# Re-ordering of the expert stage at the end of a step: router-score matmuls on the tensor engine and the second modulation on the scalar engine

A Trainium2 kernel in raw Bass, reviewed for correctness before it was run.

## The reference

~~~python
import numpy as np
import jax
import jax.numpy as jnp
def _softmax(x, axis=-1):
    return jax.nn.softmax(x, axis=axis)
def _gelu(x):
    return jax.nn.gelu(x, approximate=True)
def _silu(x):
    return jax.nn.silu(x)
def _sigmoid(x):
    return jax.nn.sigmoid(x)
def _layernorm(x, axis=-1, eps=1e-05):
    m = jnp.mean(x, axis=axis, keepdims=True)
    v = jnp.var(x, axis=axis, keepdims=True)
    return (x - m) / jnp.sqrt(v + eps)
def _scatter_add(tgt, idx, src, axis=0):
    return tgt.at[idx].add(src)
def _segment_sum(src, seg, n):
    return jax.ops.segment_sum(src, seg, n)
kernel_name = 'mk_adaln_d1_jaxref_r8_b8add2'
def setup_inputs(seed: int=0):
    np.random.seed(seed)
    _w = jnp.asarray
    def _L0_attn_setup():
        import jax, jax.numpy as jnp
        import numpy as np
        B, T, D, N, R = (2, 256, 128, 16, 64)
        key = jax.random.key(seed)
        ks = jax.random.split(key, 8)
        sc = 0.02
        return {'x': jax.random.normal(ks[0], (B, T, D), jnp.float32), 'W_in': jax.random.normal(ks[1], (2 * D, D), jnp.float32) * sc, 'conv_w': jax.random.normal(ks[2], (D, 3), jnp.float32) * sc, 'W_x': jax.random.normal(ks[3], (R + 2 * N, D), jnp.float32) * sc, 'W_dt': jax.random.normal(ks[4], (D, R), jnp.float32) * sc, 'b_dt': jnp.ones((D,), jnp.float32), 'A_log': jnp.full((D, N), -2.0, jnp.float32), 'D_param': jnp.ones((D,), jnp.float32), 'W_C': jax.random.normal(ks[5], (D, N), jnp.float32) * sc, 'W_out': jax.random.normal(ks[6], (D, D), jnp.float32) * sc}
    _L0_attn_in = _L0_attn_setup()
    def _L0_ffn_setup():
        import jax, jax.numpy as jnp
        import numpy as np
        D_MODEL = 128
        HIDDEN = 512
        N_ROUTING = 2
        key = jax.random.key(seed)
        ks = jax.random.split(key, 10)
        s = 0.02
        x = jax.random.normal(ks[0], (4, 512, D_MODEL), dtype=jnp.float32)
        gate_w = jax.random.normal(ks[1], (N_ROUTING, D_MODEL), dtype=jnp.float32) * s
        w1 = jax.random.normal(ks[2], (N_ROUTING, D_MODEL, HIDDEN), dtype=jnp.float32) * s
        b1 = jax.random.normal(ks[3], (N_ROUTING, HIDDEN), dtype=jnp.float32) * s
        w2 = jax.random.normal(ks[4], (N_ROUTING, HIDDEN, D_MODEL), dtype=jnp.float32) * s
        b2 = jax.random.normal(ks[5], (N_ROUTING, D_MODEL), dtype=jnp.float32) * s
        sw1 = jax.random.normal(ks[6], (D_MODEL, HIDDEN), dtype=jnp.float32) * s
        sb1 = jax.random.normal(ks[7], (HIDDEN,), dtype=jnp.float32) * s
        sw2 = jax.random.normal(ks[8], (HIDDEN, D_MODEL), dtype=jnp.float32) * s
        sb2 = jax.random.normal(ks[9], (D_MODEL,), dtype=jnp.float32) * s
        return {'x': x, 'gate_w': gate_w, 'w1': w1, 'b1': b1, 'w2': w2, 'b2': b2, 'sw1': sw1, 'sb1': sb1, 'sw2': sw2, 'sb2': sb2}
    _L0_ffn_in = _L0_ffn_setup()
    _L0_c = _w((lambda *s: np.random.randn(*s).astype(np.float32) * 0.05)(8, 128))
    _L0_wmod = _w((lambda *s: np.random.randn(*s).astype(np.float32) * 0.05)(128, 6 * 128) * 128 ** (-0.5))
    _d = {'L0_attn_x': _L0_attn_in['x'], 'L0_attn_W_in': _L0_attn_in['W_in'], 'L0_attn_conv_w': _L0_attn_in['conv_w'], 'L0_attn_W_x': _L0_attn_in['W_x'], 'L0_attn_W_dt': _L0_attn_in['W_dt'], 'L0_attn_b_dt': _L0_attn_in['b_dt'], 'L0_attn_A_log': _L0_attn_in['A_log'], 'L0_attn_D_param': _L0_attn_in['D_param'], 'L0_attn_W_C': _L0_attn_in['W_C'], 'L0_attn_W_out': _L0_attn_in['W_out'], 'L0_ffn_gate_w': _L0_ffn_in['gate_w'], 'L0_ffn_w1': _L0_ffn_in['w1'], 'L0_ffn_b1': _L0_ffn_in['b1'], 'L0_ffn_w2': _L0_ffn_in['w2'], 'L0_ffn_b2': _L0_ffn_in['b2'], 'L0_ffn_sw1': _L0_ffn_in['sw1'], 'L0_ffn_sb1': _L0_ffn_in['sb1'], 'L0_ffn_sw2': _L0_ffn_in['sw2'], 'L0_ffn_sb2': _L0_ffn_in['sb2'], 'L0_c': _L0_c, 'L0_wmod': _L0_wmod}
    _x0 = _d['L0_attn_x']
    _d['L0_attn_x'] = jax.random.normal(jax.random.fold_in(jax.random.key(seed), 1), (8, 512, 128), dtype=_x0.dtype)
    del _x0
    return _d
def reference(L0_attn_x, L0_attn_W_in, L0_attn_conv_w, L0_attn_W_x, L0_attn_W_dt, L0_attn_b_dt, L0_attn_A_log, L0_attn_D_param, L0_attn_W_C, L0_attn_W_out, L0_ffn_gate_w, L0_ffn_w1, L0_ffn_b1, L0_ffn_w2, L0_ffn_b2, L0_ffn_sw1, L0_ffn_sb1, L0_ffn_sw2, L0_ffn_sb2, L0_c, L0_wmod):
    def _L0_attn_ref(x, W_in, conv_w, W_x, W_dt, b_dt, A_log, D_param, W_C, W_out):
        import jax, jax.numpy as jnp
        import numpy as np
        B, T, D, N, R = (2, 256, 128, 16, 64)
        xz = jnp.einsum('btd,ed->bte', x, W_in)
        xc, z = jnp.split(xz, 2, axis=-1)
        xp = jnp.pad(xc, ((0, 0), (1, 1), (0, 0)))
        xconv = xp[:, :-2] * conv_w[:, 0] + xp[:, 1:-1] * conv_w[:, 1] + xp[:, 2:] * conv_w[:, 2]
        xs = jax.nn.silu(xconv)
        x_dbl = jnp.einsum('btd,ed->bte', xs, W_x)
        dt_param = x_dbl[..., :R]
        Bp = x_dbl[..., R:R + N]
        Cp = x_dbl[..., R + N:]
        dt = jax.nn.softplus(dt_param @ W_dt.T + b_dt) + 1e-05
        A_disc = jnp.exp(-jnp.exp(A_log)[None, None] * dt[..., None])
        Bx = Bp[:, :, None, :] * dt[..., None] * xs[..., None]
        C = Cp @ W_C.T
        def step(s, inp):
            A_t, Bx_t = inp
            s = A_t * s + Bx_t
            return (s, s.sum(-1))
        s0 = jnp.zeros((x.shape[0], D, N), x.dtype)
        _, ssum = jax.lax.scan(step, s0, (A_disc.transpose(1, 0, 2, 3), Bx.transpose(1, 0, 2, 3)))
        ssum = ssum.transpose(1, 0, 2)
        y = C * ssum + D_param * xs
        return jnp.einsum('btd,ed->bte', y, W_out) * jax.nn.silu(z)
    def _L0_ffn_ref(x, gate_w, w1, b1, w2, b2, sw1, sb1, sw2, sb2):
        import jax, jax.numpy as jnp
        import numpy as np
        D_MODEL = 128
        HIDDEN = 512
        N_ROUTING = 2
        B, S, D = x.shape
        xf = x.reshape(-1, D)
        gate_scores = xf @ gate_w.T
        gate_probs = jax.nn.softmax(gate_scores, axis=-1)
        top1 = jnp.argmax(gate_probs, axis=-1)
        one_hot = jax.nn.one_hot(top1, N_ROUTING, dtype=xf.dtype)
        masked = xf[None, :, :] * one_hot.T[:, :, None]
        h = jax.nn.relu(jnp.einsum('end,edh->enh', masked, w1) + b1[:, None, :])
        expert_out = jnp.einsum('enh,ehd->end', h, w2) + b2[:, None, :]
        routing_output = expert_out.sum(axis=0)
        shared = jax.nn.relu(xf @ sw1 + sb1) @ sw2 + sb2
        return (routing_output + shared).reshape(B, S, D)
    x = L0_attn_x
    mod = (_silu(L0_c) @ L0_wmod).reshape(L0_c.shape[0], 6, 1, -1)
    sa, ca, ga, sb, cb, gb = (mod[:, 0], mod[:, 1], mod[:, 2], mod[:, 3], mod[:, 4], mod[:, 5])
    ga = (2 * (ga >= 0) - 1) * jnp.maximum(jnp.abs(ga), 0.25)
    gb = (2 * (gb >= 0) - 1) * jnp.maximum(jnp.abs(gb), 0.25)
    h = _layernorm(x, axis=-1) * (1 + ca) + sa
    x = x + ga * _L0_attn_ref(h, L0_attn_W_in, L0_attn_conv_w, L0_attn_W_x, L0_attn_W_dt, L0_attn_b_dt, L0_attn_A_log, L0_attn_D_param, L0_attn_W_C, L0_attn_W_out)
    h = _layernorm(x, axis=-1) * (1 + cb) + sb
    x = x + gb * _L0_ffn_ref(h, L0_ffn_gate_w, L0_ffn_w1, L0_ffn_b1, L0_ffn_w2, L0_ffn_b2, L0_ffn_sw1, L0_ffn_sb1, L0_ffn_sw2, L0_ffn_sb2)
    return x
_drawn_inputs = setup_inputs
def setup_inputs(seed=0):
    import zlib
    import numpy as np
    out = dict(_drawn_inputs(seed))
    spreads = {'L0_attn_b_dt': (1.0, 0.2), 'L0_attn_A_log': (-2.0, 0.6), 'L0_attn_D_param': (1.0, 0.6)}
    factors = {'L0_attn_W_in': 8.0,
     'L0_attn_conv_w': 8.0,
     'L0_attn_W_x': 8.0,
     'L0_attn_W_C': 8.0,
     'L0_attn_W_out': 8.0,
     'L0_ffn_gate_w': 4.449,
     'L0_ffn_w1': 3.794,
     'L0_ffn_b1': 8.0,
     'L0_ffn_w2': 3.107,
     'L0_ffn_b2': 7.428,
     'L0_ffn_sw1': 3.837,
     'L0_ffn_sb1': 8.0,
     'L0_ffn_sw2': 3.105,
     'L0_ffn_sb2': 8.0}
    for name, (base, spread) in spreads.items():
        noise = np.random.default_rng([zlib.crc32(name.encode()), seed]).standard_normal(out[name].shape)
        drawn = base * np.exp(spread * noise) if base else spread * noise
        out[name] = jnp.asarray(drawn.astype(out[name].dtype))
    for name, factor in factors.items():
        out[name] = (out[name] * factor).astype(out[name].dtype)
    return out
~~~

## The kernel before

This version passed the check below.

Parts that the change does not touch are left out, as marked.

~~~python
from contextlib import ExitStack
import numpy as np
import concourse.bass as bass
from concourse import mybir
FP32 = mybir.dt.float32
FP32R = mybir.dt.float32r
BF16 = mybir.dt.bfloat16
ALU = mybir.AluOpType
ACT = mybir.ActivationFunctionType
AX = mybir.AxisListType.X
BATCH, T, D = 8, 512, 128
STATES, RANK, HIDDEN, EXPERTS = 16, 64, 512, 2
NETS = EXPERTS + 1
CHUNKS = T // 128
HCH = HIDDEN // 128
TILES = NETS * HCH
PER_UNIT = 2
UNITS = STATES // PER_UNIT
ADDS = UNITS - 1
HALF = 32
LN_EPS, DT_EPS, GATE_FLOOR = 1e-5, 1e-5, 0.25
RING = 4
G_RING = 3
COLS = {}
_at = 0
for _name, _n in (("conv", 3), ("b_dt", 1), ("a_log", STATES), ("d", 1), ("b1", TILES), ("b2", NETS),
                  ("c", BATCH), ("gate", EXPERTS)):
    COLS[_name] = (_at, _at + _n)
    _at += _n
N_COLS = _at
SLOT_TILES = [[2], [3, 4], [5], [6, 7], [8], [9, 10], [11], [0, 1]]
MASK_AFTER = SLOT_TILES[0][-1]
assert MASK_AFTER < HCH - 1 and sorted(sum(SLOT_TILES, [])) == list(range(TILES))
MISC_ORDER = [("c", -1), ("o", -1), ("dt", 1), ("x2t", -1), ("b", 1), ("xn2t", -1), ("gate", -1)]
def adaln_kernel(nc, x, xT, cols, wsq, wmod, wlow, w1, w2, sel, ident, outT):
    ctx = ExitStack()
    with ctx:
        def sb(name, shape, dt=FP32):
            return ctx.enter_context(nc.sbuf_tensor(name, shape, dt))
        def sem(name):
            return ctx.enter_context(nc.semaphore(name))
# ... lines 42 to 45 left out
        w1_sb = sb("w1_sb", [128, NETS, HIDDEN])
        w2_sb = sb("w2_sb", [128, NETS, HCH, D])
        sel_in = sb("sel_in", [128, STATES])
        ident_sb = sb("ident_sb", [128, 128])
# ... lines 50 to 57 left out
        c_silu = sb("c_silu", [128, BATCH])
        mod = sb("mod", [128, 6, BATCH])
        g_sign = sb("g_sign", [128, 2, BATCH])
        g_size = sb("g_size", [128, 2, BATCH])
        ones_col = sb("ones_col", [128, 1])
        half_neg = sb("half_neg", [128, BATCH * CHUNKS])
        eps_row = sb("eps_row", [128, CHUNKS])
        def col(name, i=0, n=1):
            return cols_sb[:, COLS[name][0] + i:COLS[name][0] + i + n]
        w_xc, w_z = wsq_sb[:, 0:D], wsq_sb[:, D:2 * D]
# ... lines 68 to 100 left out
        b_shift = sb("b_shift", [128, CHUNKS])
        h2 = sb("h2", [128, NETS, T])
        g_max = sb("g_max", [128, CHUNKS])
        g_sub = sb("g_sub", [128, CHUNKS, EXPERTS])
        g_exp = sb("g_exp", [128, CHUNKS, EXPERTS])
        g_den = sb("g_den", [128, CHUNKS])
        g_inv = sb("g_inv", [128, CHUNKS])
        g_prob = sb("g_prob", [128, CHUNKS, EXPERTS])
        g_first = sb("g_first", [128, CHUNKS], BF16)
        g_ring = sb("g_ring", [128, G_RING, T])
        net_sb = sb("net_sb", [128, T])
        out_sb = sb("out_sb", [128, T])
        bank = ctx.enter_context(nc.psum_tensor("bank", [128, 8, 512], FP32))
        misc = bank[:, 7, :]
        net_out = bank[:, 6, :]
        ld_cols, ld_wsq, ld_wmod, ld_wlow = sem("ld_cols"), sem("ld_wsq"), sem("ld_wmod"), sem("ld_wlow")
# ... lines 117 to 135 left out
        b_var_done, b_rstd_done, b_norm_done = sem("b_var_done"), sem("b_rstd_done"), sem("b_norm_done")
        xn2t_mm, h2_done = sem("xn2t_mm"), sem("h2_done")
        gate_mm, gate_dve, gate_exp = sem("gate_mm"), sem("gate_dve"), sem("gate_exp")
        mask_mm, first_done, second_done = sem("mask_mm"), sem("first_done"), sem("second_done")
        net_scaled = sem("net_scaled")
        hid_mm, hid_done, net_mm = sem("hid_mm"), sem("hid_done"), sem("net_mm")
        out_done, stored = sem("out_done"), sem("stored")
        MISC_FREED = {"b": (b_lo, 1, 1), "gate": (gate_dve, 6, 2), "c": (cs_done, 1, 1), "o": (attn_done, 1, 1),
                      "dt": (dt_act, 3, 1), "x2t": (x2_tok_done, 1, 1),
                      "xn2t": (h2_done, 1, 1)}
        def seq(tile, b):
            return tile[:, bass.ds(b * T, T)]
        def settled(eng):
            eng.wait_ge(consts_set, 4)
        def hidden_bank(parity, t):
# ... lines 151 to 158 left out
        def stages(i):
            if not isinstance(i, int):
                return dict.fromkeys(("prepare", "scan", "mix", "experts"), True)
            return {n: 0 <= i + o < BATCH for n, o in
                    (("prepare", 1), ("scan", 0), ("mix", -1), ("experts", -2))}
        FIRST_LOOPED, END_LOOPED = 3, BATCH - 1
        GROUPS = [(0, 1), (1, 2), (2, 4), (4, 6), (6, 8)]
# ... lines 166 to 176 left out
        def _(sp):
# ... lines 178 to 187 left out
            with sp.Fori(0, BATCH) as b:
                sp.wait_ge(out_done, b + 1)
                sp.dma_start(outT[:, bass.ds(b * T, T)], out_sb[:]).then_inc(stored, 16)
            sp.wait_ge(stored, 16 * BATCH)
        @block.tensor
        def _(pe):
            pe.wait_ge(ld_wmod, 16)
            pe.wait_ge(cond_done, 1)
            for m in range(6):
                last = nc.tensor.matmul(bank[:, 2, m * BATCH:(m + 1) * BATCH], wmod_sb[:, m * D:(m + 1) * D], c_silu[:],
                                        start=True, stop=True)
            last.then_inc(mod_mm, 1)
            def transposes(b, par, normalised, count):
                pe.wait_ge(normalised, count)
                if not isinstance(b, int) or b >= 2:
                    pe.wait_ge(a_h_done, b - 1)
                for c in range(CHUNKS):
                    last = nc.tensor.transpose(bank[:, 4 + par, c * 128:(c + 1) * 128], x_norm[:, par, c], ident_sb[:])
                last.then_inc(a_xt_done, 1)
            def project(b, par):
                pe.wait_ge(a_h_done, b + 1)
                if not isinstance(b, int) or b >= 2:
                    pe.wait_ge(conv_done, 2 * b - 2)
                nc.tensor.matmul(bank[:, 6 + par], w_xc, h1[:, par], start=True, stop=True).then_inc(xc_mm, 1)
                if not isinstance(b, int) or b >= 2:
                    pe.wait_ge(zs_done, b - 1)
                nc.tensor.matmul(bank[:, par], w_z, h1[:, par], start=True, stop=True).then_inc(z_mm, 1)
            pe.wait_ge(ld_ident, 16)
            transposes(0, 0, a_norm_done, CHUNKS)
            pe.wait_ge(ld_wlow, 16)
            nc.tensor.matmul(bank[:, 3, 0:D], wlow_sb[:, 0:D], wlow_sb[:, D:2 * D], start=True, stop=True)
            nc.tensor.matmul(bank[:, 3, D:2 * D], wlow_sb[:, 2 * D:3 * D], wlow_sb[:, 3 * D:4 * D],
                             start=True, stop=True).then_inc(low_mm, 1)
            pe.wait_ge(ld_wsq, 16)
            transposes(1, 1, a_norm_done, 2 * CHUNKS)
# ... lines 223 to 233 left out
            pe.wait_ge(xs_done, 1)
            nc.tensor.matmul(bank[:, 2], w_b, seq(xs_all, 0), start=True, stop=True).then_inc(b_mm, 1)
            nc.tensor.matmul(bank[:, 3], m_dt[:], seq(xs_all, 0), start=True, stop=True).then_inc(dt_mm, 1)
            pair(BATCH // 2 - 2)
            project(BATCH - 1, 1)
# ... lines 239 to 244 left out
            pe.wait_ge(ld_w2, 16)
            def misc_free(user, i):
                names = [n for n, _ in MISC_ORDER]
                at = names.index(user)
                if isinstance(i, int):
                    for n, (name, o) in enumerate(MISC_ORDER):
                        done = min(max(i + o + (n < at), 0), BATCH)
# ... lines 252 to 258 left out
            def step(i, par):
                on = stages(i)
                p, j, f = i + 1, i - 1, i - 2
                def hidden(b, parity, t):
                    if t == 0:
                        pe.wait_ge(h2_done, b + 1)
                    if t == min(HCH, MASK_AFTER + 2):
                        pe.wait_ge(first_done, b + 1)
                    if t == 2 * HCH:
                        pe.wait_ge(second_done, b + 1)
                    n = TILES * b + t - (t != MASK_AFTER + 1)
                    if not isinstance(b, int) or n > 0:
                        pe.wait_ge(hid_done, n)
                    e, m = divmod(t, HCH)
                    nc.tensor.matmul(hidden_bank(parity, t), w1_sb[:, e, m * 128:(m + 1) * 128], h2[:, e],
                                     start=True, stop=True).then_inc(hid_mm, 1)
                def output(b, t):
                    e, m = divmod(t, HCH)
                    if t == 0 and (not isinstance(b, int) or b > 0):
                        pe.wait_ge(net_scaled, b)
                    pe.wait_ge(hid_done, TILES * b + t + 1)
                    nc.tensor.matmul(net_out, w2_sb[:, e, m], g_ring[:, t % G_RING],
                                     start=(t == 0), stop=(t == TILES - 1)).then_inc(net_mm, 1)
                def experts_tiles(b, parity, k):
                    for t in SLOT_TILES[k]:
                        hidden(b, parity, t)
                        if t:
                            output(b, t - 1)
                    if t == TILES - 1:
                        output(b, t)
                for k in range(UNITS):
                    if on["scan"]:
                        if k == 0:
                            pe.wait_ge(b_lo, i + 1)
                        n = UNITS * i + k - 1
                        if not isinstance(i, int) or n > 0:
                            pe.wait_ge(scan_done, n)
                        for s in range(PER_UNIT):
                            last = nc.tensor.matmul(bank[:, PER_UNIT * (k % 2) + s], sel_sb[:, PER_UNIT * k + s],
                                                    b_two[:, par], start=True, stop=True)
                        last.then_inc(b_cast, 1)
                    if k == 1 and on["mix"]:
                        misc_free("c", i)
                        nc.tensor.matmul(misc, m_c[:], seq(xs_all, j), start=True, stop=True).then_inc(c_mm, 1)
                    if k == 2 and on["mix"]:
                        misc_free("o", i)
                        pe.wait_ge(y_done, j + 1)
                        nc.tensor.matmul(misc, w_out, y_sb, start=True, stop=True).then_inc(o_mm, 1)
                    if k == 3 and on["prepare"]:
                        if isinstance(i, int) and i == 0:
                            pe.wait_ge(conv_done, 2 * BATCH)
                            pe.wait_ge(xs_done, BATCH)
                        misc_free("dt", i)
                        nc.tensor.matmul(misc, m_dt[:], seq(xs_all, p), start=True, stop=True).then_inc(dt_mm, 1)
                    if k == 4 and on["mix"]:
                        misc_free("x2t", i)
                        pe.wait_ge(x2_done, j + 1)
                        for c in range(CHUNKS):
                            last = nc.tensor.transpose(misc[:, c * 128:(c + 1) * 128], x2_two[:, 1 - par, c], ident_sb[:])
                        last.then_inc(x2t_mm, 1)
                    if k == 5 and on["prepare"]:
                        misc_free("b", i)
                        nc.tensor.matmul(misc, w_b, seq(xs_all, p), start=True, stop=True).then_inc(b_mm, 1)
                    if k == 6 and on["mix"]:
                        misc_free("xn2t", i)
                        pe.wait_ge(b_norm_done, CHUNKS * j + CHUNKS)
                        for c in range(CHUNKS):
                            last = nc.tensor.transpose(misc[:, c * 128:(c + 1) * 128], x2_norm[:, c], ident_sb[:])
                        last.then_inc(xn2t_mm, 1)
                    if k == 7 and on["mix"]:
                        misc_free("gate", i)
                        for c in range(CHUNKS):
                            last = nc.tensor.matmul(misc[:, EXPERTS * c:EXPERTS * (c + 1)], h2[:, 0, c * 128:(c + 1) * 128],
                                                    col("gate", 0, EXPERTS), start=True, stop=True)
                        last.then_inc(gate_mm, 1)
                    if k < UNITS - 1 and on["experts"]:
                        experts_tiles(f, par, k)
                    if k == 0 and on["experts"]:
                        pe.wait_ge(hid_done, TILES * f + MASK_AFTER)
                        pe.wait_ge(gate_dve, 6 * f + 6)
                        mask = mask_bank(par)
                        for c in range(CHUNKS):
                            last = nc.tensor.matmul(mask[:, c * 128:(c + 1) * 128],
                                                    g_first[:, c:c + 1].to_broadcast([128, 128]), ident_bf[:],
                                                    start=True, stop=True)
                        last.then_inc(mask_mm, 1)
                    if k == UNITS - 1 and on["mix"]:
                        experts_tiles(j, 1 - par, k)
            run_steps(pe, step)
        @block.scalar
        def _(act):
            act.dma_start(cols_sb[:], cols).then_inc(ld_cols, 16)
            act.dma_start(wmod_sb[:], wmod).then_inc(ld_wmod, 16)
            act.dma_start(sel_in[:], sel).then_inc(ld_sel, 16)
            act.wait_ge(ld_cols, 16)
            nc.scalar.activation(c_silu[:], col("c", 0, BATCH), ACT.Silu).then_inc(cond_done, 1)
            act.wait_ge(ld_sel, 16)
            nc.scalar.activation(sel_sb[:], sel_in[:].unsqueeze(2).to_broadcast([128, STATES, 128]), ACT.Copy).then_inc(sel_done, 1)
            def modulate(b, par):
                act.wait_ge(a_xt_done, b + 1)
                if not isinstance(b, int) or b >= 2:
                    act.wait_ge(z_mm, b - 1)
                settled(act)
                nc.scalar.activation(h1[:, par], bank[:, 4 + par], ACT.Identity, bias=mod[:, 0, bass.ds(b, 1)],
                                     scale=mod[:, 1, bass.ds(b, 1)]).then_inc(a_h_done, 1)
            def middle_tap_and_z(b, par):
                act.wait_ge(xc_mm, b + 1)
                if not isinstance(b, int) or b >= 2:
                    act.wait_ge(xs_done, b - 1)
                nc.scalar.activation(conv[:, par], bank[:, 6 + par], ACT.Copy, scale=col("conv", 1)).then_inc(conv_mid, 1)
                act.wait_ge(z_mm, b + 1)
                settled(act)
                nc.scalar.activation(seq(zs_all, b), bank[:, par], ACT.Silu).then_inc(zs_done, 1)
            def silu_conv(b, par):
                act.wait_ge(conv_done, 2 * b + 2)
                settled(act)
                nc.scalar.activation(seq(xs_all, b), conv[:, par], ACT.Silu).then_inc(xs_done, 1)
            def split_b(p, par, projected):
                act.wait_ge(b_mm, p + 1)
                nc.scalar.activation(b_two[:, par], projected, ACT.Copy).then_inc(b_hi, 1)
            def dt_parts(p, projected):
                act.wait_ge(dt_mm, p + 1)
                if not isinstance(p, int) or p > 0:
                    act.wait_ge(dt_done, p)
                nc.scalar.activation(dt_pos[:], projected, ACT.Relu, bias=col("b_dt")).then_inc(dt_relu, 1)
                nc.scalar.activation(dt_abs[:], projected, ACT.Abs, bias=col("b_dt")).then_inc(dt_act, 1)
            def dt_logarithm(p):
                act.wait_ge(dt_act, 3 * p + 1)
                nc.scalar.activation(dt_abs[:], dt_abs[:], ACT.Exp, scale=-1.0).then_inc(dt_act, 1)
                act.wait_ge(dt_act, 3 * p + 2)
                nc.scalar.activation(dt_log[:], dt_abs[:], ACT.Ln, bias=ones_col[:]).then_inc(dt_act, 1)
            def decays(i, k, par):
                if k == 0:
                    act.wait_ge(dt_done, i + 1)
                n = UNITS * i + k - RING + 1
                if not isinstance(i, int) or n > 0:
                    act.wait_ge(scan_done, n)
                for s in range(PER_UNIT):
                    n = PER_UNIT * k + s
                    last = nc.scalar.activation(a_ring[:, k % RING, s, 1:T], dt_two[:, par, 1:T], ACT.Exp,
                                                scale=a_neg[:, n:n + 1])
                last.then_inc(decay_done, 1)
            act.wait_ge(mod_done, 1)
            modulate(0, 0)
            modulate(1, 1)
            middle_tap_and_z(0, 0)
            def pair(q):
                b = 2 * q + 1
                modulate(b + 1, 0)
                middle_tap_and_z(b, 1)
                silu_conv(b - 1, 0)
                modulate(b + 2, 1)
                middle_tap_and_z(b + 1, 0)
                silu_conv(b, 1)
            with act.Fori(0, BATCH // 2 - 2) as q:
                pair(q)
            split_b(0, 0, bank[:, 2])
            pair(BATCH // 2 - 2)
            middle_tap_and_z(BATCH - 1, 1)
            silu_conv(BATCH - 2, 0)
            dt_parts(0, bank[:, 3])
            silu_conv(BATCH - 1, 1)
            nc.scalar.preload_act_table_set("natural_log_exp_and_others")
            dt_logarithm(0)
            nc.scalar.activation(a_pos[:], col("a_log", 0, STATES), ACT.Exp).then_inc(a_exp_done, 1)
            act.wait_ge(a_exp_done, 1)
            nc.scalar.activation(a_neg[:], a_pos[:], ACT.Copy, scale=-1.0).then_inc(a_done, 1)
            act.wait_ge(a_done, 1)
            act.wait_ge(consts_set, 4)
            decays(0, 0, 0)
            def step(i, par):
                on = stages(i)
                p, j, f = i + 1, i - 1, i - 2
                for k in range(UNITS):
                    if k == 7 and on["experts"]:
                        act.wait_ge(net_mm, TILES * f + TILES)
                        if not isinstance(f, int) or f > 0:
                            act.wait_ge(out_done, f)
                        settled(act)
                        nc.scalar.activation(net_sb[:], net_out, ACT.Identity, bias=b2_gb[:, bass.ds(f, 1)],
                                             scale=mod[:, 5, bass.ds(f, 1)]).then_inc(net_scaled, 1)
                    if k == 3 and on["prepare"]:
                        dt_parts(p, misc)
                    if k == 4 and on["mix"]:
                        act.wait_ge(x2t_mm, j + 1)
                        if not isinstance(j, int) or j > 0:
                            act.wait_ge(b_norm_done, CHUNKS * j)
                        nc.scalar.activation(x2_tok.rearrange("p c d -> p (c d)"), misc, ACT.Copy).then_inc(x2_tok_done, 1)
                    if k == 5 and on["prepare"]:
                        split_b(p, 1 - par, misc)
                    if k == 7 and on["mix"]:
                        act.wait_ge(gate_dve, 6 * j + 2)
                        nc.scalar.activation(g_exp[:], g_sub[:], ACT.Exp).then_inc(gate_exp, 1)
                    if on["experts" if k < UNITS - 1 else "mix"]:
                        b, parity = (f, par) if k < UNITS - 1 else (j, 1 - par)
                        for t in SLOT_TILES[k]:
                            act.wait_ge(hid_mm, TILES * b + t + 1)
                            n = TILES * b + t - G_RING + 1
                            if not isinstance(b, int) or n > 0:
                                act.wait_ge(net_mm, n)
                            nc.scalar.activation(g_ring[:, t % G_RING], hidden_bank(parity, t), ACT.Relu,
                                                 bias=col("b1", t)).then_inc(hid_done, 1)
                    if k == 5 and on["mix"]:
                        act.wait_ge(b_rstd_done, 2 * j + 2)
                        for c in range(CHUNKS):
                            nc.scalar.activation(x2_norm[:, c], x2_tok[:, c], ACT.Identity, bias=b_shift[:, c:c + 1],
                                                 scale=b_rstd[:, c:c + 1]).then_inc(b_norm_done, 1)
                    if k == 6 and on["mix"]:
                        act.wait_ge(xn2t_mm, j + 1)
                        if not isinstance(j, int) or j > 0:
                            act.wait_ge(second_done, j)
                            act.wait_ge(hid_mm, TILES * j - TILES + HCH)
                        settled(act)
                        nc.scalar.activation(h2[:, 0], misc, ACT.Identity, bias=mod[:, 3, bass.ds(j, 1)],
                                             scale=mod[:, 4, bass.ds(j, 1)]).then_inc(h2_done, 1)
                    if k == 4 and on["prepare"]:
                        dt_logarithm(p)
                    if k < UNITS - 1 and on["scan"]:
                        decays(i, k + 1, par)
                    if k == UNITS - 1 and on["prepare"]:
                        decays(p, 0, 1 - par)
            run_steps(act, step)
        @block.vector
        def _(dve):
            nc.vector.memset(ones_col[:], 1.0).then_inc(consts_set, 1)
            nc.vector.memset(half_neg[:], -0.5).then_inc(consts_set, 1)
            nc.vector.memset(a_ring[:, :, :, 0:1], 0.0).then_inc(consts_set, 1)
            nc.vector.memset(eps_row[:], LN_EPS).then_inc(consts_set, 1)
            def statistics(n):
                first, end = GROUPS[n]
                dve.wait_ge(ld_x[n], 16)
                for b in range(first, end):
                    for c in range(CHUNKS):
                        last = nc.vector.bn_stats(a_stats[:, CHUNKS * b + c], x_tok[:, b, c])
                last.then_inc(a_stats_done, 1)
                g = slice(CHUNKS * first, CHUNKS * end)
                even, odd = a_stats[:, g, 0:3], a_stats[:, g, 3:6]
                dve.wait_ge(a_stats_done, n + 1)
                nc.vector.tensor_tensor(a_mean[:, g], even[:, :, 1], odd[:, :, 1], ALU.add)
                nc.vector.tensor_tensor(a_diff[:, g], even[:, :, 1], odd[:, :, 1], ALU.subtract)
                nc.vector.tensor_tensor(a_var[:, g], even[:, :, 2], odd[:, :, 2], ALU.add).then_inc(a_sum_done, 1)
                dve.wait_ge(a_sum_done, 3 * n + 1)
                nc.vector.tensor_scalar(a_mean[:, g], a_mean[:, g], 0.5, None, ALU.mult)
                nc.vector.tensor_scalar(a_var[:, g], a_var[:, g], 1.0 / D, LN_EPS, ALU.mult, ALU.add)
                nc.vector.scalar_tensor_tensor(a_diff[:, g], a_diff[:, g], 0.25, a_diff[:, g],
                                               ALU.mult, ALU.mult).then_inc(a_sum_done, 1)
                dve.wait_ge(a_sum_done, 3 * n + 2)
                nc.vector.tensor_tensor(a_var[:, g], a_var[:, g], a_diff[:, g], ALU.add).then_inc(a_sum_done, 1)
            def normalise(b, par):
                if not isinstance(b, int) or b >= 2:
                    dve.wait_ge(a_xt_done, b - 1)
                for c in range(CHUNKS):
                    stat = bass.ds(b * CHUNKS + c, 1)
                    nc.vector.tensor_scalar(x_norm[:, par, c], x_tok[:, bass.ds(b, 1), c], a_mean[:, stat],
                                            a_rstd[:, stat], ALU.subtract, ALU.mult).then_inc(a_norm_done, 1)
            def convolve(b, par):
                xc = bank[:, 6 + par]
                dve.wait_ge(conv_mid, b + 1)
                nc.vector.scalar_tensor_tensor(conv[:, par, 1:T], xc[:, 0:T - 1], col("conv", 0), conv[:, par, 1:T],
                                               ALU.mult, ALU.add).then_inc(conv_done, 1)
                dve.wait_ge(conv_done, 2 * b + 1)
                nc.vector.scalar_tensor_tensor(conv[:, par, 0:T - 1], xc[:, 1:T], col("conv", 2), conv[:, par, 0:T - 1],
                                               ALU.mult, ALU.add).then_inc(conv_done, 1)
            def b_low(p, par, projected):
# ... lines 523 to 535 left out
            mps = bank[:, 2, 0:6 * BATCH].rearrange("p (m b) -> p m b", b=BATCH)
            nc.vector.tensor_copy(mod[:], mps).then_inc(mod_step, 1)
            nc.vector.tensor_tensor(b2_sum[:], col("b2", 0), col("b2", 1), ALU.add).then_inc(mod_step, 1)
            dve.wait_ge(mod_step, 2)
            gates, scales = mod[:, 2:6:3], mod[:, 1:5:3]
            nc.vector.tensor_scalar(scales, scales, 1.0, None, ALU.add).then_inc(mod_step, 1)
            nc.vector.tensor_scalar(g_sign[:], gates, 0.0, 2.0, ALU.is_ge, ALU.mult).then_inc(mod_step, 1)
            nc.vector.tensor_scalar(g_size[:], gates, -1.0, GATE_FLOOR, ALU.mult, ALU.max).then_inc(mod_step, 1)
            nc.vector.tensor_tensor(b2_sum[:], b2_sum[:], col("b2", 2), ALU.add).then_inc(mod_step, 1)
            dve.wait_ge(mod_step, 6)
            nc.vector.tensor_tensor(g_size[:], gates, g_size[:], ALU.max).then_inc(mod_step, 1)
            dve.wait_ge(mod_step, 7)
            nc.vector.scalar_tensor_tensor(gates, g_sign[:], -1.0, g_size[:], ALU.add, ALU.mult).then_inc(mod_step, 1)
            dve.wait_ge(mod_step, 8)
            nc.vector.tensor_scalar(b2_gb[:], mod[:, 5], b2_sum[:], None, ALU.mult).then_inc(mod_done, 1)
            dve.wait_ge(a_rstd_done, 2)
            normalise(1, 1)
# ... lines 553 to 571 left out
            def step(i, par):
                on = stages(i)
                p, j, f = i + 1, i - 1, i - 2
                for k in range(UNITS):
                    pair = bank[:, PER_UNIT * (k % 2):PER_UNIT * (k % 2) + PER_UNIT]
                    if on["scan"]:
# ... lines 578 to 581 left out
                        nc.vector.tensor_tensor(pair, pair, u_rep, ALU.mult).then_inc(bu_done, 1)
                    if k == 1 and on["mix"]:
                        dve.wait_ge(c_mm, j + 1)
                        dve.wait_ge(sum_done, j + 1)
                        nc.vector.tensor_tensor(y_sb, misc, s_sum[:], ALU.mult).then_inc(cs_done, 1)
                        dve.wait_ge(cs_done, j + 1)
                        nc.vector.scalar_tensor_tensor(y_sb, seq(xs_all, j), col("d"), y_sb,
                                                       ALU.mult, ALU.add).then_inc(y_done, 1)
                    if k == 2 and on["mix"]:
                        dve.wait_ge(o_mm, j + 1)
                        nc.vector.scalar_tensor_tensor(attn, misc, mod[:, 2, bass.ds(j, 1)], seq(zs_all, j),
                                                       ALU.mult, ALU.mult).then_inc(attn_done, 1)
                    if k == 5 and on["prepare"]:
                        b_low(p, 1 - par, misc)
                    if k == 4 and on["mix"]:
                        dve.wait_ge(x2_tok_done, j + 1)
                        for c in range(CHUNKS):
# ... lines 599 to 603 left out
                    if k == 5 and on["prepare"]:
                        dt_sum(p, 1 - par)
                    if k == 7 and on["mix"]:
                        scores = misc[:, 0:EXPERTS * CHUNKS].rearrange("p (c e) -> p c e", e=EXPERTS)
                        dve.wait_ge(gate_mm, j + 1)
                        nc.vector.tensor_reduce(g_max[:], scores, AX, ALU.max).then_inc(gate_dve, 1)
                        dve.wait_ge(gate_dve, 6 * j + 1)
                        nc.vector.tensor_tensor(g_sub[:], scores, g_max[:].unsqueeze(2).to_broadcast([128, CHUNKS, EXPERTS]),
                                                ALU.subtract).then_inc(gate_dve, 1)
                    if on["scan"]:
                        dve.wait_ge(bu_done, UNITS * i + k + 1)
                        dve.wait_ge(decay_done, UNITS * i + k + 1)
                        n = units_released(i, k)
                        if not isinstance(i, int) or UNITS * i + k >= RING:
                            dve.wait_ge(units_added, n)
                        nc.vector.tensor_tensor_scan(
# ... lines 620 to 622 left out
                    if k == 0 and on["experts"]:
                        dve.wait_ge(mask_mm, f + 1)
                        nc.vector.tensor_tensor(h2[:, 1], mask_bank(par), h2[:, 0],
                                                ALU.mult).then_inc(first_done, 1)
                    if k == 7 and on["mix"]:
                        dve.wait_ge(gate_exp, j + 1)
                        nc.vector.tensor_reduce(g_den[:], g_exp[:], AX, ALU.add).then_inc(gate_dve, 1)
                        dve.wait_ge(gate_dve, 6 * j + 3)
                        nc.vector.reciprocal(g_inv[:], g_den[:]).then_inc(gate_dve, 1)
                        dve.wait_ge(gate_dve, 6 * j + 4)
                        nc.vector.tensor_tensor(g_prob[:], g_exp[:], g_inv[:].unsqueeze(2).to_broadcast([128, CHUNKS, EXPERTS]),
                                                ALU.mult).then_inc(gate_dve, 1)
                        dve.wait_ge(gate_dve, 6 * j + 5)
# ... lines 636 to 638 left out
        def _(pool):
# ... lines 640 to 645 left out
            def normalise(n):
                b = 2 * n + 3
                tokens = bass.ds(CHUNKS * b, CHUNKS)
                pool.wait_ge(a_xt_done, 2 * n + 2)
                nc.gpsimd.tensor_tensor(x_norm[:, 1], x_tok[:].rearrange("p b c d -> p (b c) d")[:, tokens],
# ... lines 651 to 666 left out
            def step(i, par):
                on = stages(i)
                p, j, f = i + 1, i - 1, i - 2
                for k in range(UNITS):
                    if k == 4 and on["mix"]:
                        pool.wait_ge(b_mv_done, (CHUNKS + 1) * (j + 1))
                        if not isinstance(j, int) or j > 0:
                            pool.wait_ge(b_norm_done, CHUNKS * j)
                        nc.gpsimd.tensor_tensor(b_var[:], b_mv[:, :, 1], eps_row[:], ALU.add)
# ... lines 676 to 679 left out
                        nc.gpsimd.tensor_tensor(b_shift[:], neg_mean[:], b_rstd[:], ALU.mult).then_inc(b_rstd_done, 1)
                    if k == 2 and on["mix"]:
                        pool.wait_ge(attn_done, j + 1)
                        if not isinstance(j, int) or j > 1:
                            pool.wait_ge(out_done, j - 1)
                        nc.gpsimd.tensor_tensor(x2_two[:, 1 - par].rearrange("p c t -> p (c t)"), attn, seq(x_res, j),
                                                ALU.add).then_inc(x2_done, 1)
                    if on["scan"] and k:
                        pool.wait_ge(scan_done, UNITS * i + k + 1)
                        n = ADDS * i + k - 1
                        if not isinstance(i, int) or n > 0:
                            pool.wait_ge(units_added, n)
                        if k == 1 and (not isinstance(i, int) or i > 0):
                            pool.wait_ge(sum_done, i)
                        into = s_ring[:, 0] if k == 1 else s_acc[:]
                        nc.gpsimd.tensor_tensor(s_acc[:], into, s_ring[:, k % RING], ALU.add).then_inc(units_added, 1)
                    if k == 0 and on["experts"]:
                        pool.wait_ge(first_done, f + 1)
                        nc.gpsimd.tensor_tensor(h2[:, 2], h2[:, 0], h2[:, 1], ALU.subtract).then_inc(second_done, 1)
                    if k == 5 and on["prepare"]:
                        make_u(p, 1 - par)
                if on["scan"]:
                    pool.wait_ge(units_added, ADDS * i + ADDS)
                    if not isinstance(i, int) or i > 0:
                        pool.wait_ge(cs_done, i)
                    nc.gpsimd.tensor_tensor(s_sum[:], s_acc[:, 0], s_acc[:, 1], ALU.add).then_inc(sum_done, 1)
                if on["experts"]:
                    pool.wait_ge(net_scaled, f + 1)
                    if not isinstance(f, int) or f > 0:
                        pool.wait_ge(stored, 16 * f)
                    nc.gpsimd.tensor_tensor(out_sb[:], net_sb[:], x2_two[:, par].rearrange("p c t -> p (c t)"),
                                            ALU.add).then_inc(out_done, 1)
            run_steps(pool, step)
def kernel(**inputs):
# ... lines 714 to 732 left out
    arrays = {
        "x": x,
        "xT": x.reshape(BATCH * T, D).T,
        "cols": np.concatenate([g["L0_attn_conv_w"], g["L0_attn_b_dt"][:, None], g["L0_attn_A_log"],
                                g["L0_attn_D_param"][:, None], b1.reshape(TILES, 128).T, b2.T, g["L0_c"].T,
                                g["L0_ffn_gate_w"].T], 1),
        "wsq": np.concatenate([g["L0_attn_W_in"].T, g["L0_attn_W_out"].T, b_rows, zeros, b_rows, zeros,
# ... lines 740 to 742 left out
        "w1": w1,
        "w2": w2.reshape(NETS, HCH, 128, D).transpose(2, 0, 1, 3),
        "sel": sel,
        "ident": np.eye(128, dtype=np.float32),
# ... lines 747 to 749 left out
    aps = [nc.dram_tensor(k, v.shape, mybir.dt.from_np(v.dtype), kind="ExternalInput").ap() for k, v in arrays.items()]
    outT = nc.dram_tensor("outT", (D, BATCH * T), FP32, kind="ExternalOutput").ap()
# ... lines 752 to 755 left out
~~~

## The change

The change shortens the path from the second layer norm to the first expert tiles. On the scalar engine the modulation that writes `h2[:, 0]` now comes ahead of slot 6's expert ReLU, so `h2_done` rises sooner. On the tensor engine slot 7 now issues the first two hidden tiles of batch `j` as soon as `h2` is ready, and the four small gate matmuls follow them. Arithmetic, buffers and semaphore counts stay as they were.

~~~diff
--- before.py
+++ after.py
@@ -324,14 +324,8 @@
                         pe.wait_ge(b_norm_done, CHUNKS * j + CHUNKS)
                         for c in range(CHUNKS):
                             last = nc.tensor.transpose(misc[:, c * 128:(c + 1) * 128], x2_norm[:, c], ident_sb[:])
                         last.then_inc(xn2t_mm, 1)
-                    if k == 7 and on["mix"]:
-                        misc_free("gate", i)
-                        for c in range(CHUNKS):
-                            last = nc.tensor.matmul(misc[:, EXPERTS * c:EXPERTS * (c + 1)], h2[:, 0, c * 128:(c + 1) * 128],
-                                                    col("gate", 0, EXPERTS), start=True, stop=True)
-                        last.then_inc(gate_mm, 1)
                     if k < UNITS - 1 and on["experts"]:
                         experts_tiles(f, par, k)
                     if k == 0 and on["experts"]:
                         pe.wait_ge(hid_done, TILES * f + MASK_AFTER)
@@ -343,8 +337,14 @@
                                                     start=True, stop=True)
                         last.then_inc(mask_mm, 1)
                     if k == UNITS - 1 and on["mix"]:
                         experts_tiles(j, 1 - par, k)
+                    if k == 7 and on["mix"]:
+                        misc_free("gate", i)
+                        for c in range(CHUNKS):
+                            last = nc.tensor.matmul(misc[:, EXPERTS * c:EXPERTS * (c + 1)], h2[:, 0, c * 128:(c + 1) * 128],
+                                                    col("gate", 0, EXPERTS), start=True, stop=True)
+                        last.then_inc(gate_mm, 1)
             run_steps(pe, step)
         @block.scalar
         def _(act):
             act.dma_start(cols_sb[:], cols).then_inc(ld_cols, 16)
@@ -445,8 +445,16 @@
                             act.wait_ge(b_norm_done, CHUNKS * j)
                         nc.scalar.activation(x2_tok.rearrange("p c d -> p (c d)"), misc, ACT.Copy).then_inc(x2_tok_done, 1)
                     if k == 5 and on["prepare"]:
                         split_b(p, 1 - par, misc)
+                    if k == 6 and on["mix"]:
+                        act.wait_ge(xn2t_mm, j + 1)
+                        if not isinstance(j, int) or j > 0:
+                            act.wait_ge(second_done, j)
+                            act.wait_ge(hid_mm, TILES * j - TILES + HCH)
+                        settled(act)
+                        nc.scalar.activation(h2[:, 0], misc, ACT.Identity, bias=mod[:, 3, bass.ds(j, 1)],
+                                             scale=mod[:, 4, bass.ds(j, 1)]).then_inc(h2_done, 1)
                     if k == 7 and on["mix"]:
                         act.wait_ge(gate_dve, 6 * j + 2)
                         nc.scalar.activation(g_exp[:], g_sub[:], ACT.Exp).then_inc(gate_exp, 1)
                     if on["experts" if k < UNITS - 1 else "mix"]:
@@ -462,16 +470,8 @@
                         act.wait_ge(b_rstd_done, 2 * j + 2)
                         for c in range(CHUNKS):
                             nc.scalar.activation(x2_norm[:, c], x2_tok[:, c], ACT.Identity, bias=b_shift[:, c:c + 1],
                                                  scale=b_rstd[:, c:c + 1]).then_inc(b_norm_done, 1)
-                    if k == 6 and on["mix"]:
-                        act.wait_ge(xn2t_mm, j + 1)
-                        if not isinstance(j, int) or j > 0:
-                            act.wait_ge(second_done, j)
-                            act.wait_ge(hid_mm, TILES * j - TILES + HCH)
-                        settled(act)
-                        nc.scalar.activation(h2[:, 0], misc, ACT.Identity, bias=mod[:, 3, bass.ds(j, 1)],
-                                             scale=mod[:, 4, bass.ds(j, 1)]).then_inc(h2_done, 1)
                     if k == 4 and on["prepare"]:
                         dt_logarithm(p)
                     if k < UNITS - 1 and on["scan"]:
                         decays(i, k + 1, par)
~~~

## The check

The check is the build for the chip, then a run in the instruction-level simulator with its race detector on. The run must end, and the outputs must be finite and agree with the reference within bounds. The ways it can end:

A. it passes
B. a data race: two accesses to the same memory (SBUF, PSUM or DRAM) that nothing orders, a PSUM bank conflict among them
C. a semaphore race: a wait that different increments can meet, or an increment or clear that is not ordered with a wait and can change what the wait sees
D. deadlock or hang: instructions wait on each other for ever, whether the build finds the cycle, the simulator stops, or the run times out
E. NaN or inf turns up in an output or on the way
F. wrong values: finite, but they differ from the reference by more than the check allows
G. a read of memory that was never written or still holds another tile's data, or an access out of bounds
H. the build refuses the kernel: no space, an operand or instruction that the hardware rules do not allow, or a check of the builder such as low-precision accumulation
I. the chip stops the program with an error

## The review, before the run

Two program orders move. No count, operand or buffer changes, so the risk lies in in-order queues waiting on one another.

**Slot 7, PE against ACT and DVE (least trusted).** PE now runs `experts_tiles(j, 1 - par, k)` before the gate matmuls. `SLOT_TILES[7]` is `[0, 1]`, so the call issues `hidden(j, 0)`, `hidden(j, 1)` and, because `if t:` holds at t = 1, `output(j, 0)`. That last one executes `pe.wait_ge(hid_done, TILES * b + t + 1)`, which is `hid_done >= 12j + 1`.

Only the ACT ReLU increments `hid_done`. Tiles 0 to 11 of every earlier batch give 12j, so the missing increment is ACT's ReLU of tile 0 of batch j. In slot 7 ACT reaches that ReLU only after `act.wait_ge(gate_dve, 6 * j + 2)` and the `g_exp` activation, which the change leaves in front of the ReLU loop.

`gate_dve` reaches 6j + 2 only after DVE's `g_max` reduce and `g_sub` subtract. Both stand behind `dve.wait_ge(gate_mm, j + 1)`. The only increment of `gate_mm` is on the last gate matmul, now behind `output(j, 0)` in PE's program.

With numbers for the first mix step, i = 1, j = 0:
- PE: `hidden(0, 0)` has n = -1 and `hidden(0, 1)` has n = 0, so neither waits on `hid_done`. `hid_mm` becomes 2. `output(0, 0)` skips `net_scaled` and waits for `hid_done >= 1`, which is at 0.
- ACT waits for `gate_dve >= 2`, which is at 0.
- DVE waits for `gate_mm >= 1`, which is at 0. This wait also precedes slot 7's scan.
- Pool then waits for `scan_done >= 16`, which stays at 15, and SP waits for `out_done >= 1`.

No other engine raises any of the three semaphores, and each queue runs in order. The cycle is PE → ACT → DVE → PE. In the old order the gate matmuls preceded the tiles, so `gate_mm` did not depend on `hid_done` for batch j. Moving the gate matmuls between `hidden(j, 1)` and `output(j, 0)`, or moving ACT's `g_exp` behind the two ReLUs, would break the cycle.

**Slot 6, ACT.** The moved modulation waits for `xn2t_mm >= j + 1`. PE issues those transposes before slot 6's `experts_tiles(f, par, 6)`, so they do not need tile 11's ReLU. They need `b_norm_done >= 4j + 4`, which ACT supplied in slot 5. No cycle here.

**`h2[:, 0]` overwritten sooner.** Its readers for batch j-1 are hidden tiles 0 to 3, the gate matmuls, DVE's mask product and Pool's subtraction.
- `hid_mm >= 12j - 8` covers the four tiles.
- `second_done >= j` covers Pool and, through `first_done`, DVE.
- The mask depends on the gate results, which covers the gate matmuls.
- Tile 11 reads `h2[:, 2]`, which this write does not touch.

**`misc` (bank 7).** The gate matmuls still call `misc_free("gate", i)`, which relies on `h2_done` after the transposed data has been read. The next user still waits on `gate_dve`. Safe.

**`g_ring`.** The ReLU waits `net_mm >= 12b + t - 2` are unchanged. Tile 11 needs output 8, which PE issued in an earlier slot. Safe.

**`net_out` (bank 6).** `output(j, 0)` starts a fresh accumulation after `net_scaled >= j`. ACT does that scaling at the head of slot 7, before its gate wait. Safe.

**Shapes, dtypes, numerics, uninitialised reads.** Both moved blocks are textually identical to the old ones. Nothing new for the build to refuse.

At i = 1 the experts stage is off for slots 0 to 6, so the ACT reorder has no effect before the stop. No race comes first.

Chances: A 2%, B 2%, C 1%, D 93%, E 0%, F 1%, G 0%, H 1%, I 0%.

Forecast: D.

## The result

The version deadlocked.

~~~text
DeadlockException: Deadlock detected!
simulate(): machine quiescent with 14 timeline(s) still parked — deadlock:
  core 0 I-1358: parked on SemWait { wait: SyncWait { sync_type: semaphore, id: 168, ant_name: Some("gate_dve"), wait_mode: sem_ge_imm, wait_value: Some(2), wait_reg: None }, receive_overhead_ns: 8 }
  core 0 I-1360: parked on DeviceAcquire { device: Engine { engine: Activation, component: WAIT_STAGE }, role: OTHER, parts: DeviceParts { mask: 65535, mode: 0 } }
  core 0 I-1362: parked on DeviceAcquire { device: Engine { engine: Activation, component: WAIT_STAGE }, role: OTHER, parts: DeviceParts { mask: 65535, mode: 0 } }
  core 0 I-1364: parked on DeviceAcquire { device: Engine { engine: Activation, component: WAIT_STAGE }, role: OTHER, parts: DeviceParts { mask: 65535, mode: 0 } }
  core 0 I-2297: parked on SemWait { wait: SyncWait { sync_type: semaphore, id: 167, ant_name: Some("gate_mm"), wait_mode: sem_ge_imm, wait_value: Some(1), wait_reg: None }, receive_overhead_ns: 7 }
  core 0 I-2299: parked on DeviceAcquire { device: Engine { engine: DVE, component: WAIT_STAGE }, role: OTHER, parts: DeviceParts { mask: 65535, mode: 0 } }
  core 0 I-2302: parked on DeviceAcquire { device: Engine { engine: DVE, component: WAIT_STAGE }, role: OTHER, parts: DeviceParts { mask: 65535, mode: 0 } }
  core 0 I-2922: parked on SemWait { wait: SyncWait { sync_type: semaphore, id: 149, ant_name: Some("scan_done"), wait_mode: sem_ge_imm, wait_value: Some(16), wait_reg: None }, receive_overhead_ns: 8 }
  core 0 I-293: parked on DeviceAcquire { device: Engine { engine: PE, component: WAIT_STAGE }, role: OTHER, parts: DeviceParts { mask: 65535, mode: 0 } }
  core 0 I-293: parked on SemWait { wait: SyncWait { sync_type: semaphore, id: 175, ant_name: Some("hid_done"), wait_mode: sem_ge_imm, wait_value: Some(1), wait_reg: None }, receive_overhead_ns: 29 }
  core 0 I-297: parked on DeviceAcquire { device: Engine { engine: PE, component: WAIT_STAGE }, role: OTHER, parts: DeviceParts { mask: 65535, mode: 0 } }
  core 0 I-3262: parked on SemWait { wait: SyncWait { sync_type: semaphore, id: 177, ant_name: Some("out_done"), wait_mode: sem_ge_reg, wait_value: None, wait_reg: Some("SP_tmp_68") }, receive_overhead_ns: 0 }
  Core 0: DVE waits for PE, PE waits for ACT, ACT waits for DVE.
  The program has branches, so an instruction said to be still to come may never run.
[cut]
~~~

## The repair

A later version passed the same check. Against the failing version:

~~~diff
--- before.py
+++ after.py
@@ -319,37 +319,37 @@
                     if k == 5 and on["prepare"]:
                         misc_free("b", i)
                         nc.tensor.matmul(misc, w_b, seq(xs_all, p), start=True, stop=True).then_inc(b_mm, 1)
                     if k == 6 and on["mix"]:
                         misc_free("xn2t", i)
                         pe.wait_ge(b_norm_done, CHUNKS * j + CHUNKS)
                         for c in range(CHUNKS):
                             last = nc.tensor.transpose(misc[:, c * 128:(c + 1) * 128], x2_norm[:, c], ident_sb[:])
                         last.then_inc(xn2t_mm, 1)
+                    if k == 7 and on["mix"]:
+                        misc_free("gate", i)
+                        for c in range(CHUNKS):
+                            last = nc.tensor.matmul(misc[:, EXPERTS * c:EXPERTS * (c + 1)], h2[:, 0, c * 128:(c + 1) * 128],
+                                                    col("gate", 0, EXPERTS), start=True, stop=True)
+                        last.then_inc(gate_mm, 1)
                     if k < UNITS - 1 and on["experts"]:
                         experts_tiles(f, par, k)
                     if k == 0 and on["experts"]:
                         pe.wait_ge(hid_done, TILES * f + MASK_AFTER)
                         pe.wait_ge(gate_dve, 6 * f + 6)
                         mask = mask_bank(par)
                         for c in range(CHUNKS):
                             last = nc.tensor.matmul(mask[:, c * 128:(c + 1) * 128],
                                                     g_first[:, c:c + 1].to_broadcast([128, 128]), ident_bf[:],
                                                     start=True, stop=True)
                         last.then_inc(mask_mm, 1)
                     if k == UNITS - 1 and on["mix"]:
                         experts_tiles(j, 1 - par, k)
-                    if k == 7 and on["mix"]:
-                        misc_free("gate", i)
-                        for c in range(CHUNKS):
-                            last = nc.tensor.matmul(misc[:, EXPERTS * c:EXPERTS * (c + 1)], h2[:, 0, c * 128:(c + 1) * 128],
-                                                    col("gate", 0, EXPERTS), start=True, stop=True)
-                        last.then_inc(gate_mm, 1)
             run_steps(pe, step)
         @block.scalar
         def _(act):
             act.dma_start(cols_sb[:], cols).then_inc(ld_cols, 16)
             act.dma_start(wmod_sb[:], wmod).then_inc(ld_wmod, 16)
             act.dma_start(sel_in[:], sel).then_inc(ld_sel, 16)
             act.wait_ge(ld_cols, 16)
             nc.scalar.activation(c_silu[:], col("c", 0, BATCH), ACT.Silu).then_inc(cond_done, 1)
             act.wait_ge(ld_sel, 16)
@@ -440,18 +440,23 @@
                     if k == 3 and on["prepare"]:
                         dt_parts(p, misc)
                     if k == 4 and on["mix"]:
                         act.wait_ge(x2t_mm, j + 1)
                         if not isinstance(j, int) or j > 0:
                             act.wait_ge(b_norm_done, CHUNKS * j)
                         nc.scalar.activation(x2_tok.rearrange("p c d -> p (c d)"), misc, ACT.Copy).then_inc(x2_tok_done, 1)
                     if k == 5 and on["prepare"]:
                         split_b(p, 1 - par, misc)
+                    if k == 5 and on["mix"]:
+                        act.wait_ge(b_rstd_done, 2 * j + 2)
+                        for c in range(CHUNKS):
+                            nc.scalar.activation(x2_norm[:, c], x2_tok[:, c], ACT.Identity, bias=b_shift[:, c:c + 1],
+                                                 scale=b_rstd[:, c:c + 1]).then_inc(b_norm_done, 1)
                     if k == 6 and on["mix"]:
                         act.wait_ge(xn2t_mm, j + 1)
                         if not isinstance(j, int) or j > 0:
                             act.wait_ge(second_done, j)
                             act.wait_ge(hid_mm, TILES * j - TILES + HCH)
                         settled(act)
                         nc.scalar.activation(h2[:, 0], misc, ACT.Identity, bias=mod[:, 3, bass.ds(j, 1)],
                                              scale=mod[:, 4, bass.ds(j, 1)]).then_inc(h2_done, 1)
                     if k == 7 and on["mix"]:
@@ -460,23 +465,18 @@
                     if on["experts" if k < UNITS - 1 else "mix"]:
                         b, parity = (f, par) if k < UNITS - 1 else (j, 1 - par)
                         for t in SLOT_TILES[k]:
                             act.wait_ge(hid_mm, TILES * b + t + 1)
                             n = TILES * b + t - G_RING + 1
                             if not isinstance(b, int) or n > 0:
                                 act.wait_ge(net_mm, n)
                             nc.scalar.activation(g_ring[:, t % G_RING], hidden_bank(parity, t), ACT.Relu,
                                                  bias=col("b1", t)).then_inc(hid_done, 1)
-                    if k == 5 and on["mix"]:
-                        act.wait_ge(b_rstd_done, 2 * j + 2)
-                        for c in range(CHUNKS):
-                            nc.scalar.activation(x2_norm[:, c], x2_tok[:, c], ACT.Identity, bias=b_shift[:, c:c + 1],
-                                                 scale=b_rstd[:, c:c + 1]).then_inc(b_norm_done, 1)
                     if k == 4 and on["prepare"]:
                         dt_logarithm(p)
                     if k < UNITS - 1 and on["scan"]:
                         decays(i, k + 1, par)
                     if k == UNITS - 1 and on["prepare"]:
                         decays(p, 0, 1 - par)
             run_steps(act, step)
         @block.vector
         def _(dve):
~~~

## Which parts matter

Each of these was run through the same check:

- only the part of the repair at lines 328 to 328 (from `if k < UNITS - 1 and on["experts"]:`) of the failing version: failed with a data race ("PsumBankConflict: PSUM bank conflict (core 0): DVE READ(bank) and the earlier PE WRITE(bank) both use PSUM bank 7, partitions 0-31, and nothing orders them: the earlier instruction is PE instruction #172 and engine DVE is only synchronized with PE instructions through #168. Two engines may not access one 2048-byte PSUM bank within the same 32-partition quadrant at the same time, reads included and whether or not their bytes overlap (here partitions 0-127 on PE and 0-127 on DVE): the bank is one single-ported RAM per partition and the hardware does not ar")
- only the part of the repair at lines 449 to 449 (from `if k == 6 and on["mix"]:`) of the failing version: failed with a data race ("RaceCondition: Single-core race (core 0) / WRITE(x_norm) without proper synchronization with prior op WRITE(x_norm) which is Activation instruction #84, but this WRITE is only synchronized with Activation instructions through #79. / Prior Instruction I-1344 : ACT Activation wait:S[b_rstd_done]>=2 out=[dt.float32@x_norm_set:[[1024, 128], [1, 128]]] in=[dt.float32@x_tok_set:[[4096, 128], [1, 128]], dt.float32@b_shift_set:[[4, 128], [1, 1]], dt.float32@b_rstd_set:[[4, 128], [1, 1]], 0] func=ActivationFunctionType.Identity  update:S[b_norm_done]++1")
- the repair without its part at lines 341 to 346 (from `if k == 7 and on["mix"]:`) of the failing version: failed with a data race ("PsumBankConflict: PSUM bank conflict (core 0): DVE READ(bank) and the earlier PE WRITE(bank) both use PSUM bank 7, partitions 0-31, and nothing orders them: the earlier instruction is PE instruction #172 and engine DVE is only synchronized with PE instructions through #168. Two engines may not access one 2048-byte PSUM bank within the same 32-partition quadrant at the same time, reads included and whether or not their bytes overlap (here partitions 0-127 on PE and 0-127 on DVE): the bank is one single-ported RAM per partition and the hardware does not ar")
- the repair without its part at lines 469 to 473 (from `if k == 5 and on["mix"]:`) of the failing version: failed with a data race ("RaceCondition: Single-core race (core 0) / WRITE(x_norm) without proper synchronization with prior op WRITE(x_norm) which is Activation instruction #84, but this WRITE is only synchronized with Activation instructions through #79. / Prior Instruction I-1344 : ACT Activation wait:S[b_rstd_done]>=2 out=[dt.float32@x_norm_set:[[1024, 128], [1, 128]]] in=[dt.float32@x_tok_set:[[4096, 128], [1, 128]], dt.float32@b_shift_set:[[4, 128], [1, 1]], dt.float32@b_rstd_set:[[4, 128], [1, 1]], 0] func=ActivationFunctionType.Identity  update:S[b_norm_done]++1")
- only the part of the repair at lines 341 to 346 (from `if k == 7 and on["mix"]:`) of the failing version: deadlocked, as before
- only the part of the repair at lines 469 to 473 (from `if k == 5 and on["mix"]:`) of the failing version: deadlocked, as before

## Why

**The fault.** The new order on PE closes a cycle over `hid_done`, `gate_dve` and `gate_mm` in slot 7. The immediate wait values fix the trip: `scan_done` 16 is `UNITS * i + k + 1` with i = 1 and k = 7, so j = 0.

- PE: `experts_tiles(j, 1 - par, k)` now stands before the gate matmuls. `SLOT_TILES[7]` is `[0, 1]`, so the call issues `hidden` for tiles 0 and 1, then `output(b, t - 1)` for tile 0. That runs `pe.wait_ge(hid_done, TILES * b + t + 1)`, which is `hid_done` 1. The gate matmuls, the only raisers of `gate_mm`, come later in PE's code.
- ACT: the first ReLU, which would raise `hid_done` to 1, stands after `act.wait_ge(gate_dve, 6 * j + 2)`, which is 2.
- DVE: the `g_max` and `g_sub` instructions that raise `gate_dve` to 2 stand after `dve.wait_ge(gate_mm, j + 1)`, which is 1.

The tool shows these three waits among the parked ones, and says "DVE waits for PE, PE waits for ACT, ACT waits for DVE." Pool's `scan_done` 16 is a consequence, since slot 7's scan follows DVE's `gate_mm` wait. SP's `out_done` wait is another.

**What removes it.** The cure has two halves: the gate matmuls inserted at line 328 and the later copy removed at lines 341 to 346. PE's code is then again that of the version which passed. `gate_mm` no longer depends on `hid_done` of the same batch, so this cures the cause.

The runs of parts agree. With line 328 alone, or the repair without 341 to 346, the run no longer stops in a deadlock but in a PSUM bank conflict. By reading, two copies raise `gate_mm` twice per batch. After batch 0 it is already 2, so DVE's wait at j = 1 is met before that batch's gate matmuls. The gap from #168 to #172 fits four gate matmuls behind slot 7's `b_cast` pair, though lines left out prevent a full count. Removing 341 to 346 alone leaves nobody to raise `gate_mm`, and it deadlocked.

**What has nothing to do with it.** The insertion at 449 and the removal at 469 to 473 move the `x2_norm` activations ahead of slot 5's expert ReLUs. At i = 1 the experts stage is off (f = -1) in slots 0 to 6, so this changes no order before the stop.

Runs with only half of that move say nothing about the cycle. Two copies write the same tiles twice, and the race is reported on the `b_rstd_done` >= 2 write, which is slot 5 of i = 1. With no copy, `b_norm_done` is never raised and, by reading, PE would stop in slot 6. The parked list of that run is not printed.

The other half of the failing change, the `h2[:, 0]` modulation ahead of slot 6's ReLU, is kept by the repair, which passed. It is not the cause.

**Not settled.** The pair 328 and 341 to 346 without the `x2_norm` move was not run. Reading finds no remaining cycle, so by reading that pair is the smallest part of the repair that removes it without raising `gate_mm` twice per batch (not run). Placing the gate matmuls between `hidden` of tile 1 and `output` of tile 0, or ACT's `g_exp` behind the ReLUs, would also open the cycle by reading (not run).

## On a chip

It would hang on a chip too: the cycle lies in the program order of three engines, and the Trainium skill's "TensorE: Matmul & The Clock Gate" says matmuls keep program order, with ScalarE and VectorE strict FIFO. The skill's "Debugging Trainium Hangs" names an unsatisfiable set of semaphore waits as a cause of hangs, ending in an execution timeout. No chip run is shown.

## The review in hindsight

The review was right in letter and cause. The deciding step was to expand `experts_tiles` for `[0, 1]` and see that `if t:` makes it issue `output(j, 0)`, which "executes `pe.wait_ge(hid_done, TILES * b + t + 1)`". The helper's name and the two hidden tiles alone would have looked harmless.

It then found the one engine that raises each of the three semaphores and placed the missing increments behind that engine's own wait. Its numbers for i = 1, j = 0 match the parked list: `hid_done` 1, `gate_dve` 2, `gate_mm` 1, and Pool on `scan_done` 16.

It also cleared the slot 6 modulation move, and the passing repair keeps that move. The two alternative repairs it names were not run. No real flaw shows.

## What to carry to other kernels

When a block that raises a semaphore is moved later in an engine's queue, list every wait it now stands behind, including those inside helper calls. Follow each such wait to every instruction that can raise the semaphore to its value and read what that engine waits for first; if the increments still missing can come only through the moved block of the same trip, the queues deadlock on the first trip where that holds. When undoing such a move, move the block whole: running only the inserted half left two copies, and the runs ended in data races.
